# A change to a kernel

A Trainium2 kernel in Tile for eight cores. Each change is traced through the code before it is run; then its result is given, and at the end why.

## The inputs

From the reference program:

~~~python
kernel_name = 'mk_seq_preln_d1_jaxref_r8_dd3721'
_drawn_inputs = setup_float32
def setup_float32(seed: int=0):
    np.random.seed(seed)
    _w = jnp.asarray
    def _L0_attn_setup():
        import jax, jax.numpy as jnp
        import numpy as np
        B, L, D_IN, D_OUT, H, WIN = (1, 256, 128, 128, 16, 64)
        D_H = D_OUT // H
        key = jax.random.key(0)
        ks = jax.random.split(key, 5)
        s = 0.02
        return {'x': jax.random.normal(ks[0], (B, L, D_IN), dtype=jnp.float32), 'Wq': jax.random.normal(ks[1], (D_IN, D_OUT), dtype=jnp.float32) * s, 'Wk': jax.random.normal(ks[2], (D_IN, D_OUT), dtype=jnp.float32) * s, 'Wv': jax.random.normal(ks[3], (D_IN, D_OUT), dtype=jnp.float32) * s, 'Wo': jax.random.normal(ks[4], (D_OUT, D_IN), dtype=jnp.float32) * s}
    _L0_attn_in = _L0_attn_setup()
    def _L0_ffn_setup():
        import jax, jax.numpy as jnp
        import numpy as np
        TOP_K = 2
        CAPACITY_FACTOR = 1.0
        key = jax.random.key(0)
        ks = jax.random.split(key, 4)
        sl, bs, hs, ffn, E = (256, 8, 128, 512, 8)
        x = jax.random.normal(ks[0], (sl, bs, hs), dtype=jnp.float32)
        w_router = jax.random.normal(ks[1], (hs, E), dtype=jnp.float32) * 0.02
        w1 = jax.random.normal(ks[2], (E, hs, ffn), dtype=jnp.float32) * 0.02
        w2 = jax.random.normal(ks[3], (E, ffn, hs), dtype=jnp.float32) * 0.02
        bias = jnp.zeros((1, 1, hs), dtype=jnp.float32)
        return {'x': x, 'w_router': w_router, 'w1': w1, 'w2': w2, 'bias': bias}
    _L0_ffn_in = _L0_ffn_setup()
    _d = {'L0_attn_x': _L0_attn_in['x'], 'L0_attn_Wq': _L0_attn_in['Wq'], 'L0_attn_Wk': _L0_attn_in['Wk'], 'L0_attn_Wv': _L0_attn_in['Wv'], 'L0_attn_Wo': _L0_attn_in['Wo'], 'L0_ffn_w_router': _L0_ffn_in['w_router'], 'L0_ffn_w1': _L0_ffn_in['w1'], 'L0_ffn_w2': _L0_ffn_in['w2'], 'L0_ffn_bias': _L0_ffn_in['bias']}
    _x0 = _d['L0_attn_x']
    _d['L0_attn_x'] = jax.random.normal(jax.random.fold_in(jax.random.key(0), 1), (8, 1024, 128), dtype=_x0.dtype)
    del _x0
    return _d
def setup_float32(seed=0):
    import zlib
    import numpy as np
    out = dict(_drawn_inputs(seed))
    spreads = {'L0_ffn_bias': (0.0, 0.1)}
    factors = {'L0_attn_Wq': 8.0,
     'L0_attn_Wk': 8.0,
     'L0_attn_Wv': 8.0,
     'L0_attn_Wo': 7.971,
     'L0_ffn_w_router': 5.303,
     'L0_ffn_w1': 4.756,
     'L0_ffn_w2': 4.689}
    for name, (base, spread) in spreads.items():
        noise = np.random.default_rng([zlib.crc32(name.encode()), seed]).standard_normal(out[name].shape)
        drawn = base * np.exp(spread * noise) if base else spread * noise
        out[name] = jnp.asarray(drawn.astype(out[name].dtype))
    for name, factor in factors.items():
        out[name] = (out[name] * factor).astype(out[name].dtype)
    return out
def setup_inputs():
    return {k: jnp.asarray(v).astype(jnp.bfloat16) for k, v in setup_float32(0).items()}
~~~

## The kernel

This version passes the check below. Lines that stand in the diff are not repeated here, as marked.

~~~python
import ml_dtypes
import numpy as np
import concourse.bass as bass
from concourse import mybir
F32 = mybir.dt.float32
BF16 = mybir.dt.bfloat16
F16 = mybir.dt.float16
ALU = mybir.AluOpType
AF = mybir.ActivationFunctionType
AX = mybir.AxisListType
CORES = ("core_a", "core_b", "hbm")
SSCALE = 2.0**-16
def input_shard_spec():
    return {"L0_attn_x": (CORES, None, None)}
def _consts():
    p = np.arange(128)
    s = p // 32
    i = p % 32
    ident = np.eye(128)
    selT = (i[:, None] == i[None, :]).astype(np.float32)
    c = np.arange(96)
    age = c[None, :] - i[:, None]
    tri = np.where((age >= 0) & (age < 64), 0.0, -30000.0)
    tri4 = np.tile(tri, (1, 4))
    hm = np.repeat(((p // 8) % 4)[:, None] == np.arange(4)[None, :], 32, axis=1)
    vm = np.repeat(s[:, None] == np.arange(4)[None, :], 8, axis=1)
    ca = np.concatenate([ident, selT, tri4, hm, vm], 1).astype(np.float16)
    iota = np.tile((1000 + np.tile(np.arange(64), 8))[None, :], (128, 1))
    lstrict = (p[:, None] < p[None, :]).astype(np.float32)
    cb = np.concatenate([lstrict, iota], 1).astype(np.float16)
    tb = np.tile(-1e-6 * np.arange(8), (128, 2))
    cf = tb.astype(np.float32)
    sones = (((np.arange(32) // 8)[None, :] == s[:, None]) * SSCALE).astype(ml_dtypes.bfloat16)
    lt = np.repeat((np.arange(8)[None, :] < np.arange(8)[:, None]), 8, axis=1)
    return ca, cb, cf, sones, lt.astype(np.float32)
def kernel(tc, ins, outs):
    nc = tc.nc
    x, out = ins["L0_attn_x"], outs[0]
    pid = nc.sync.partition_id()
    ca_d, cb_d, cf_d, so_d, lt_d = [nc.inline_tensor(a, name=f"cst{k}") for k, a in enumerate(_consts())]
    Q = range(4)
    with (
        tc.tile_pool(name="w", bufs=1) as wp,
        tc.tile_pool(name="act", bufs=1) as ap,
        tc.tile_pool(name="tmp", bufs=2) as tp,
        tc.tile_pool(name="psb", bufs=2, space=bass.MemoryType.PSUM) as pb,
        tc.tile_pool(name="psa", bufs=2, space=bass.MemoryType.PSUM) as pa,
        tc.tile_pool(name="pss", bufs=2, space=bass.MemoryType.PSUM) as pss,
    ):
        big = lambda: pb.tile([128, 2, 512], F32, name="big")
        accb = lambda: pa.tile([128, 512], F32, name="accb")
        sm = lambda: pss.tile([128, 512], F32, name="sm")
        sm16 = lambda: pss.tile([128, 1024], F16, name="sm16", tag="sm")
        xv = x[0].rearrange("(q p c) d -> p q c d", q=4, c=2)
        xs = [ap.tile([128, 2, 128], BF16, name=f"xs{q}") for q in Q]
        ca = wp.tile([128, 800], F16, name="ca")
        cf = wp.tile([128, 16], F32, name="cf")
        cb = wp.tile([128, 640], F16, name="cb")
        sones = wp.tile([128, 32], BF16, name="sones")
        wqkv = [wp.tile([128, 128], BF16, name=f"wqkv{k}") for k in range(4)]
        wr = wp.tile([128, 8], BF16, name="wr")
        bias = wp.tile([128, 128], BF16, name="bias")
        lt = wp.tile([128, 64], F32, name="lt")
        w1 = wp.tile([128, 8, 512], BF16, name="w1")
        w2 = wp.tile([128, 8, 4, 128], BF16, name="w2")
        nc.sync.dma_start(out=xs[0][:], in_=xv[:, 0])
        nc.scalar.dma_start(out=ca[:, 0:128], in_=ca_d[:, 0:128])
        nc.sync.dma_start(out=xs[1][:], in_=xv[:, 1])
        nc.scalar.dma_start(out=wqkv[0][:], in_=ins["L0_attn_Wq"][:, :])
        nc.sync.dma_start(out=wqkv[1][:], in_=ins["L0_attn_Wk"][:, :])
        nc.scalar.preload_act_table_set("natural_log_exp_and_others")
        nc.sync.dma_start(out=wqkv[2][:], in_=ins["L0_attn_Wv"][:, :])
        nc.sync.dma_start(out=ca[:, 128:800], in_=ca_d[:, 128:800])
        nc.sync.dma_start(out=xs[2][:], in_=xv[:, 2])
        nc.sync.dma_start(out=xs[3][:], in_=xv[:, 3])
        nc.sync.dma_start(out=sones[:], in_=so_d[:, :])
        nc.sync.dma_start(out=wqkv[3][:], in_=ins["L0_attn_Wo"][:, :])
        nc.sync.dma_start(out=wr[:], in_=ins["L0_ffn_w_router"][:, :])
        nc.sync.dma_start(out=cf[:], in_=cf_d[:, :])
        nc.sync.dma_start(out=cb[:], in_=cb_d[:, :])
        nc.sync.dma_start(out=bias[:], in_=ins["L0_ffn_bias"][0].broadcast_to([128, 128]))
        nc.sync.dma_start(out=lt[:], in_=lt_d[bass.ds(pid, 1), :].broadcast_to([128, 64]))
        for e2 in range(2):
            es = slice(4 * e2, 4 * e2 + 4)
            nc.sync.dma_start(out=w1[:, es], in_=ins["L0_ffn_w1"][es].rearrange("e h f -> h e f"))
        for e2 in range(2):
            es = slice(4 * e2, 4 * e2 + 4)
            nc.sync.dma_start(out=w2[:, es], in_=ins["L0_ffn_w2"][es].rearrange("e (f c) h -> f e c h", c=4))
        ident, selT, tri4 = ca[:, 0:128], ca[:, 128:256], ca[:, 256:640]
        hm = ca[:, 640:768].rearrange("p (s i) -> p s i", s=4)
        vm = ca[:, 768:800].rearrange("p (s d) -> p s d", s=4)
        lstrict, iota = cb[:, 0:128], cb[:, 128:640]
        ones = wp.tile([128, 128], F16, name="ones")
        mhalf = wp.tile([128, 2], F32, name="mhalf")
        nc.gpsimd.memset(mhalf[:], -0.5)
# ... lines 96 to 251 stand in the diff
                nc.vector.max(out=m8[:, q, c], in_=lg[:, q, c])
# ... lines 253 to 263 stand in the diff
                out=OH[q][:], in0=qv[:].unsqueeze(3).broadcast_to([128, 2, 8, 64]),
                in1=iota.rearrange("p (e j) -> p e j", e=8).unsqueeze(1).broadcast_to([128, 2, 8, 64]), op=ALU.is_equal,
            )
# ... lines 267 to 281 stand in the diff
                    rv, lstrict, sel[:, :, c : c + 1].broadcast_to(sh), start=(c == 0), stop=False, skip_group_check=True
                )
            nc.tensor.matmul(rv[:, :, 1], ident, sel[:, :, 0], start=False, stop=False, skip_group_check=True)
            for q in range(3):
                for c in range(2):
                    nc.tensor.matmul(
                        rps[:, 16 * (q + 1) : 64], ones[:],
# ... lines 289 to 305 stand in the diff
            nc.vector.reciprocal(out=se[:], in_=se[:])
# ... lines 307 to 313 stand in the diff
            nc.vector.tensor_reduce(out=base[:], in_=cm[:].rearrange("p r e -> p e r"), axis=AX.X, op=ALU.add)
            rk = tp.tile([128, 8, 8], F32, name="rk")
            nc.vector.tensor_tensor(
                out=rk[:], in0=rks[:].rearrange("p (a e) -> p a e", e=8),
                in1=base[:].unsqueeze(1).broadcast_to([128, 8, 8]), op=ALU.add,
            )
            nc.vector.scalar_tensor_tensor(
                out=W16[:].rearrange("p q c e -> p (q c) e"), in0=rk[:], scalar=2047.5, in1=ex[:],
                op0=ALU.is_lt, op1=ALU.mult,
# ... lines 323 to 361 stand in the diff
                    nc.tensor.matmul(
                        ps[64 * c : 64 * c + 64, e : e + 1], OH[q][:, c, e], W16[:, q, c, e : e + 1],
                        start=True, stop=True,
# ... lines 365 to 387 stand in the diff
                out=mine[q][:].rearrange("p (c d) -> p c d", c=2), in0=ops[:, :, 0:128], in1=x2[q][:], op=ALU.add
            )
        def ship(q, cc, sem):
            inc = cc.remote_dma_broadcast_einops(every[q][:], mine[q][:], remote_sem=sem, repeat="R p f -> S p R f")
            cc.wait_inc(sem, inc, acquire=[every[q][:]])
# ... lines 393 to 418 stand in the diff
~~~

## The check

Each version is built for the chip and then run in the instruction-level simulator with its race detector on. The run must end, and the outputs must be finite and agree with the reference within bounds. A version can fail by a data race, a semaphore race, a deadlock, NaN or inf, wrong values, a read of memory that it has not written, or a refusal by the build. The simulator fills memory that was never written with NaN and refuses most reads of bytes that still belong to an earlier tile. Tile gives a tile its slot at its first write; tiles of one tag take their slots in the order in which the code first writes them, while other ready work may be reordered; a deadlock over slots is found when the kernel is built. The race detector takes semaphore waits and drains, with what follows from them, as order. Queue order serves between TensorE's matmuls and transposes, except in the row-tile case below; on another engine it does not order a compute instruction's write after an earlier compute instruction's read, whatever the distance. It also counts as data races, when nothing orders them, two engines on one PSUM bank and 32-partition quadrant, reads included; two matmuls from different row tiles of one tiling mode into one bank and quadrant; and two Pool instructions in which different Q7 cores both read or both write the same 16 partitions, the cores being counted from each operand's start partition. A wait on an engine's compute instruction covers its earlier compute instructions. Most reads of SBUF or PSUM bytes last written under another tensor's name are refused, padding included.

## Change 1, to the kernel above

~~~diff
--- before.py
+++ after.py
@@ -96,156 +96,177 @@
         eps = wp.tile([128, 1], F32, name="eps")
         nc.vector.memset(eps[:], 1e-5)
         nc.vector.memset(ones[:], 1.0)
-        def layernorm(src, dst, on_act):
-            st = tp.tile([128, 2, 6], F32, name="st")
-            mv = tp.tile([128, 2, 2], F32, name="mv")
+        def bn(src):
+            st = tp.tile([128, 2, 6], F32, name="st", bufs=4)
+            mv = tp.tile([128, 2, 2], F32, name="mv", bufs=8)
             for c in range(2):
                 nc.vector.bn_stats(out=st[:, c], in_=src[:, c])
+            for c in range(2):
                 nc.vector.bn_aggr(out=mv[:, c], in_=st[:, c])
-            rstd = tp.tile([128, 2], F32, name="rstd")
-            if on_act:
-                nc.scalar.activation(rstd[:], mv[:, :, 1], AF.Ln, bias=eps[:])
-                nc.scalar.activation(rstd[:], rstd[:], AF.Exp, scale=-0.5)
-            else:
-                nc.gpsimd.tensor_scalar(out=rstd[:], in0=mv[:, :, 1], scalar1=1e-5, scalar2=None, op0=ALU.add)
-                nc.gpsimd.tensor_tensor(out=rstd[:], in0=rstd[:], in1=mhalf[:], op=ALU.pow)
+            return mv
+        def rstd_act(mv):
+            r = tp.tile([128, 2], F32, name="rstd", bufs=8)
+            nc.scalar.activation(r[:], mv[:, :, 1], AF.Ln, bias=eps[:])
+            nc.scalar.activation(r[:], r[:], AF.Exp, scale=-0.5)
+            return r
+        def rstd_pool(mv):
+            r = tp.tile([128, 2], F32, name="rstd", bufs=8)
+            nc.gpsimd.tensor_scalar(out=r[:], in0=mv[:, :, 1], scalar1=1e-5, scalar2=None, op0=ALU.add)
+            nc.gpsimd.tensor_tensor(out=r[:], in0=r[:], in1=mhalf[:], op=ALU.pow)
+            return r
+        def normalize(src, dst, mv, r):
             for c in range(2):
                 nc.vector.tensor_scalar(
-                    out=dst[:, c], in0=src[:, c], scalar1=mv[:, c, 0:1], scalar2=rstd[:, c : c + 1],
+                    out=dst[:, c], in0=src[:, c], scalar1=mv[:, c, 0:1], scalar2=r[:, c : c + 1],
                     op0=ALU.subtract, op1=ALU.mult,
                 )
         qT = [ap.tile([128, 320], F16, name=f"qT{q}") for q in Q]
         kx = [ap.tile([128, 8, 4, 32], F16, name=f"kx{q}") for q in Q]
         vx = [ap.tile([128, 8, 4, 4, 8], F16, name=f"vx{q}") for q in Q]
+        kT = [ap.tile([128, 256], F16, name=f"kT{q}") for q in Q]
+        vc = [ap.tile([128, 8, 4, 8], F16, name=f"vc{q}") for q in Q]
+        xnT = [ap.tile([128, 256], F16, name=f"xnT{q}") for q in Q]
         nc.gpsimd.memset(qT[3][:, 256:320], 0.0)
-        def head(q):
-            xn = tp.tile([128, 2, 128], F16, name="xn")
-            layernorm(xs[q], xn, True)
-            xt_ps = sm16()
-            for c in range(2):
-                nc.tensor.transpose(xt_ps[:, c * 128 : (c + 1) * 128], xn[:, c], ident)
-            xnT = tp.tile([128, 256], F16, name="xnT")
+        S = {}
+        def h_bn(q):
+            S["mv", q] = bn(xs[q])
+            S["r", q] = rstd_act(S["mv", q])
+        def h_norm(q):
+            xn = tp.tile([128, 2, 128], F16, name="xn", bufs=3)
+            normalize(xs[q], xn, S["mv", q], S["r", q])
+            ps = sm16()
+            for c in range(2):
+                nc.tensor.transpose(ps[:, c * 128 : (c + 1) * 128], xn[:, c], ident)
+            S["hps", q] = ps
+        def h_qk(q):
             nc.vector.tensor_copy(
-                out=xnT[:].rearrange("p (t c) -> p c t", c=2),
-                in_=xt_ps[:, 0:256].rearrange("p (c t) -> p c t", c=2),
+                out=xnT[q][:].rearrange("p (t c) -> p c t", c=2),
+                in_=S["hps", q][:, 0:256].rearrange("p (c t) -> p c t", c=2),
             )
             ps = sm()
-            nc.tensor.matmul(ps[:, 0:256], wqkv[0][:], xnT[:], start=True, stop=True)
-            nc.tensor.matmul(ps[:, 256:512], wqkv[1][:], xnT[:], start=True, stop=True)
-            kT = tp.tile([128, 256], F16, name="kT")
+            nc.tensor.matmul(ps[:, 0:256], wqkv[0][:], xnT[q][:], start=True, stop=True)
+            nc.tensor.matmul(ps[:, 256:512], wqkv[1][:], xnT[q][:], start=True, stop=True)
+            nc.scalar.copy(kT[q][:], ps[:, 256:512])
             nc.scalar.copy(qT[q][:, 0:256], ps[:, 0:256])
-            nc.scalar.copy(kT[:], ps[:, 256:512])
             if q:
                 nc.gpsimd.tensor_copy(out=qT[q - 1][:, 256:320], in_=qT[q][:, 0:64])
-            nc.vector.tensor_tensor(
-                out=kx[q][:], in0=kT[:].rearrange("p (b i) -> p b i", i=32).unsqueeze(2).broadcast_to([128, 8, 4, 32]),
+        def h_kx(q):
+            nc.vector.tensor_tensor(
+                out=kx[q][:],
+                in0=kT[q][:].rearrange("p (b i) -> p b i", i=32).unsqueeze(2).broadcast_to([128, 8, 4, 32]),
                 in1=hm.unsqueeze(1).broadcast_to([128, 8, 4, 32]), op=ALU.mult,
             )
+        def h_v(q):
             ps = sm()
             for b in range(8):
                 for s in range(4):
                     nc.tensor.matmul(
-                        ps[32 * s : 32 * s + 32, 32 * b : 32 * b + 32], xnT[:, 32 * b : 32 * b + 32],
+                        ps[32 * s : 32 * s + 32, 32 * b : 32 * b + 32], xnT[q][:, 32 * b : 32 * b + 32],
                         wqkv[2][:].rearrange("p (g s d) -> p g s d", g=4, s=4)[:, :, s], start=True, stop=True,
                     )
-            vc = tp.tile([128, 8, 4, 8], F16, name="vc")
-            nc.scalar.copy(vc[:].rearrange("p b g d -> p (b g d)"), ps[:, 0:256])
+            nc.scalar.copy(vc[q][:].rearrange("p b g d -> p (b g d)"), ps[:, 0:256])
+        def h_vx(q):
             sh = [128, 32, 4, 8]
             nc.vector.tensor_tensor(
                 out=vx[q][:].rearrange("p b g s d -> p (b g) s d"),
-                in0=vc[:].rearrange("p b g d -> p (b g) d").unsqueeze(2).broadcast_to(sh),
+                in0=vc[q][:].rearrange("p b g d -> p (b g) d").unsqueeze(2).broadcast_to(sh),
                 in1=vm.unsqueeze(1).broadcast_to(sh), op=ALU.mult,
             )
         acc = [None] * 4
         first = [0] * 4
         tri2 = tri4.rearrange("p (j k c) -> p j k c", j=4, k=3)[:, :, 0:3:2]
-        def attn(q):
-            for u in range(2):
-                if q + u == 0:
-                    acc[0] = accb()
-                if u == 1 and q < 3:
-                    acc[q + 1] = accb()
-                ps = [big(), big()]
+        quads = [slice(32 * g, 32 * g + 32) for g in range(4)]
+        def sc(G):
+            q, u = divmod(G, 2)
+            ps = [big(), big()]
+            for g in range(4):
+                nc.tensor.matmul(
+                    ps[g // 2][:, g % 2, 0:384].rearrange("p (j k c) -> p j k c", j=4, k=3)[:, :, 0:3:2],
+                    selT[quads[g]], tri2[quads[g]], start=True, stop=False, skip_group_check=True,
+                )
+            for j in range(4):
+                b = 4 * u + j
                 for g in range(4):
-                    r = slice(32 * g, 32 * g + 32)
-                    nc.tensor.matmul(
-                        ps[g // 2][:, g % 2, 0:384].rearrange("p (j k c) -> p j k c", j=4, k=3)[:, :, 0:3:2],
-                        selT[r], tri2[r], start=True, stop=False, skip_group_check=True,
-                    )
-                for j in range(4):
-                    b = 4 * u + j
-                    for g in range(4):
-                        r = slice(32 * g, 32 * g + 32)
-                        nc.tensor.matmul(
-                            ps[g // 2][:, g % 2, j * 96 : (j + 1) * 96], kx[q][r, b].rearrange("p s i -> p (s i)"),
-                            qT[q][r, b * 32 : b * 32 + 96], start=False, stop=True, skip_group_check=True,
-                        )
-                Ps = []
-                for gp in range(2):
-                    P = tp.tile([128, 2, 384], BF16, name="P", bufs=6)
-                    nc.scalar.activation(P[:], ps[gp][:, :, 0:384], AF.Exp, scale=8.0**-0.5)
-                    Ps.append(P)
-                for j in range(4):
-                    b = 4 * u + j
-                    gb = 8 * q + b
-                    for qq in (q, q + 1):
-                        lo, hi = max(32 * gb, 256 * qq), min(32 * gb + 96, 256 * qq + 256)
-                        if lo >= hi or qq > 3:
-                            continue
-                        for k in range(2):
-                            for g in range(4):
-                                r = slice(32 * g, 32 * g + 32)
-                                lhsT = vx[q][:, b, g].rearrange("p s d -> p (s d)") if k == 0 else sones[:]
-                                oo = k * 256 - 256 * qq
-                                nc.tensor.matmul(
-                                    acc[qq][r, lo + oo : hi + oo], lhsT,
-                                    Ps[g // 2][:, g % 2, j * 96 + lo - 32 * gb : j * 96 + hi - 32 * gb],
-                                    start=(first[qq] < 4), stop=False, skip_group_check=True,
-                                )
-                                first[qq] += 1
-        order = mybir.DependencyInfo(mybir.DependencyClass.NoSync, mybir.DependencyReason.DATA)
-        pre_gelu = []
+                    nc.tensor.matmul(
+                        ps[g // 2][:, g % 2, j * 96 : (j + 1) * 96], kx[q][quads[g], b].rearrange("p s i -> p (s i)"),
+                        qT[q][quads[g], b * 32 : b * 32 + 96], start=False, stop=True, skip_group_check=True,
+                    )
+            Ps = []
+            for gp in range(2):
+                P = tp.tile([128, 2, 384], BF16, name="P", bufs=6)
+                nc.scalar.activation(P[:], ps[gp][:, :, 0:384], AF.Exp, scale=8.0**-0.5)
+                Ps.append(P)
+            S["P", G] = Ps
+        def pv(G):
+            q, u = divmod(G, 2)
+            Ps = S["P", G]
+            if G == 0:
+                acc[0] = accb()
+            if u == 1 and q < 3:
+                acc[q + 1] = accb()
+            for j in range(4):
+                b = 4 * u + j
+                gb = 8 * q + b
+                for qq in (q, q + 1):
+                    lo, hi = max(32 * gb, 256 * qq), min(32 * gb + 96, 256 * qq + 256)
+                    if lo >= hi or qq > 3:
+                        continue
+                    for k in range(2):
+                        for g in range(4):
+                            lhsT = vx[q][:, b, g].rearrange("p s d -> p (s d)") if k == 0 else sones[:]
+                            oo = k * 256 - 256 * qq
+                            nc.tensor.matmul(
+                                acc[qq][quads[g], lo + oo : hi + oo], lhsT,
+                                Ps[g // 2][:, g % 2, j * 96 + lo - 32 * gb : j * 96 + hi - 32 * gb],
+                                start=(first[qq] < 4), stop=False, skip_group_check=True,
+                            )
+                            first[qq] += 1
         x2 = [ap.tile([128, 2, 128], F32, name=f"x2{q}") for q in Q]
         xf = [ap.tile([128, 2, 128], F16, name=f"xf{q}") for q in Q]
         sel = ap.tile([128, 4, 2, 8], F16, name="sel")
         lg = ap.tile([128, 4, 2, 8], F32, name="lg")
         m8 = ap.tile([128, 4, 2, 8], F32, name="m8")
         OH = [ap.tile([128, 2, 8, 64], F16, name=f"OH{q}") for q in Q]
-        def post(q):
+        def p_ctx(q):
             ls = tp.tile([128, 256], F32, name="ls")
             nc.scalar.activation(ls[:], acc[q][:, 256:512], AF.Ln)
-            last_exp = nc.scalar.activation(ls[:], ls[:], AF.Exp, scale=-1.0)
-            if q == 3:
-                pre = nc.scalar.preload_act_table_set("gelu_apprx_tanh_and_others")
-                tc.add_manual_dep(pre.ins, last_exp.ins.name, order, reason="table order")
-                pre_gelu.append(pre.ins.name)
-            ctx = tp.tile([128, 256], F16, name="ctx")
+            nc.scalar.activation(ls[:], ls[:], AF.Exp, scale=-1.0)
+            ctx = ap.tile([128, 256], F16, name=f"ctx{q}")
             nc.vector.scalar_tensor_tensor(
                 out=ctx[:], in0=acc[q][:, 0:256], scalar=SSCALE, in1=ls[:], op0=ALU.mult, op1=ALU.mult
             )
+            S["ctx", q] = ctx
+        def p_res(q):
             ps = sm()
+            S["pps", q] = ps
             for c in range(2):
                 nc.tensor.matmul(
-                    ps[:, c * 128 : c * 128 + 128], ctx[:].rearrange("p (t c) -> p c t", c=2)[:, c], wqkv[3][:],
+                    ps[:, c * 128 : c * 128 + 128], S["ctx", q][:].rearrange("p (t c) -> p c t", c=2)[:, c], wqkv[3][:],
                     start=True, stop=True,
                 )
             nc.vector.tensor_tensor(
                 out=x2[q][:], in0=ps[:, 0:256].rearrange("p (c d) -> p c d", c=2), in1=xs[q][:], op=ALU.add
             )
-            layernorm(x2[q], xf[q], False)
+            S["mv2", q] = bn(x2[q])
+            S["r2", q] = rstd_pool(S["mv2", q])
+        def p_norm(q):
+            normalize(x2[q], xf[q], S["mv2", q], S["r2", q])
             nc.gpsimd.tensor_tensor(
                 out=x2[q][:], in0=x2[q][:], in1=bias[:].unsqueeze(1).broadcast_to([128, 2, 128]), op=ALU.add
             )
-            xt_ps = ps[:, 256:384].bitcast(F16)
+            xt_ps = S["pps", q][:, 256:384].bitcast(F16)
             for c in range(2):
                 nc.tensor.transpose(xt_ps[:, c * 128 : (c + 1) * 128], xf[q][:, c], ident)
+        def p_rt(q):
+            ps = S["pps", q]
             xfT = tp.tile([128, 256], F16, name="xfT")
-            nc.vector.tensor_copy(out=xfT[:], in_=xt_ps[:, 0:256])
-            ps = ps[:, 384:512]
-            for c in range(2):
-                nc.tensor.matmul(ps[:, c * 8 : c * 8 + 8], xfT[:, c * 128 : (c + 1) * 128], wr[:], start=True, stop=True)
-            nc.vector.tensor_tensor(
-                out=lg[:, q], in0=ps[:, 0:16].rearrange("p (c e) -> p c e", c=2),
+            nc.vector.tensor_copy(out=xfT[:], in_=ps[:, 256:384].bitcast(F16))
+            for c in range(2):
+                nc.tensor.matmul(
+                    ps[:, 384 + c * 8 : 392 + c * 8], xfT[:, c * 128 : (c + 1) * 128], wr[:], start=True, stop=True
+                )
+            nc.vector.tensor_tensor(
+                out=lg[:, q], in0=ps[:, 384:400].rearrange("p (c e) -> p c e", c=2),
                 in1=cf[:].rearrange("p (c e) -> p c e", c=2), op=ALU.add,
             )
             for c in range(2):
@@ -253,11 +274,14 @@
             nc.vector.tensor_tensor(
                 out=sel[:, q], in0=lg[:, q], in1=m8[:, q, :, 1:2].broadcast_to([128, 2, 8]), op=ALU.is_ge
             )
-            ps = ps[:, 64:128]
-            nc.tensor.matmul(ps[:, 0:16], lstrict, sel[:, q].rearrange("p c e -> p (c e)"), start=True, stop=True)
+            nc.tensor.matmul(
+                ps[:, 448:464], lstrict, sel[:, q].rearrange("p c e -> p (c e)"), start=True, stop=True
+            )
+        def p_oh(q):
+            ps = S["pps", q]
             qv = tp.tile([128, 2, 8], F16, name="qv")
             nc.vector.scalar_tensor_tensor(
-                out=qv[:], in0=sel[:, q], scalar=1000.0, in1=ps[:, 0:16].rearrange("p (c e) -> p c e", c=2),
+                out=qv[:], in0=sel[:, q], scalar=1000.0, in1=ps[:, 448:464].rearrange("p (c e) -> p c e", c=2),
                 op0=ALU.mult, op1=ALU.add,
             )
             nc.vector.tensor_tensor(
@@ -267,15 +291,17 @@
         W16 = ap.tile([128, 4, 2, 8], F16, name="W16")
         ct = ap.tile([128, 8], F32, name="ct")
         cts = ap.tile([128, 8, 8], F32, name="cts")
-        def ranks(cc, recv):
+        rks = ap.tile([128, 64], F32, name="rks")
+        ex = ap.tile([128, 8, 8], F32, name="rex")
+        def r_send(cc, recv):
             sh = [128, 4, 2, 8]
             cps = sm()
             nc.tensor.matmul(cps[:, 0:64], ones[:], sel[:].rearrange("p q c e -> p (q c e)"), start=True, stop=True)
             nc.vector.tensor_reduce(
                 out=ct[:], in_=cps[:, 0:64].rearrange("p (a e) -> p e a", e=8), axis=AX.X, op=ALU.add
             )
-            inc = cc.remote_dma_broadcast_einops(cts[:], ct[:], remote_sem=recv, repeat="R p f -> S p R f")
-            rps = cps[:, 128:192]
+            S["inc"] = cc.remote_dma_broadcast_einops(cts[:], ct[:], remote_sem=recv, repeat="R p f -> S p R f")
+            rps = sm()
             rv = rps[:, 0:64].rearrange("p (q c e) -> p q c e", q=4, c=2)
             for c in range(2):
                 nc.tensor.matmul(
@@ -289,17 +315,16 @@
                         sel[:, q, c : c + 1].broadcast_to([128, 2 * (3 - q), 8]),
                         start=False, stop=False, skip_group_check=True,
                     )
-            rks = ap.tile([128, 64], F32, name="rks")
             nc.vector.tensor_copy(out=rks[:], in_=rps[:, 0:64])
+        def r_soft():
             l3 = lg[:].rearrange("p q c e -> p (q c) e")
             m3 = m8[:].rearrange("p q c e -> p (q c) e")
             d = tp.tile([128, 8, 8], F32, name="rd")
             nc.vector.tensor_tensor(out=d[:], in0=l3, in1=m3[:, :, 0:1].broadcast_to([128, 8, 8]), op=ALU.subtract)
             t = tp.tile([128, 8, 8], F32, name="rt")
-            nc.scalar.activation(t[:], d[:], AF.Tanh, scale=0.5)
+            tanh = nc.scalar.activation(t[:], d[:], AF.Tanh, scale=0.5)
             nc.vector.tensor_scalar(out=d[:], in0=t[:], scalar1=-1.0, scalar2=1.0, op0=ALU.mult, op1=ALU.add)
             nc.vector.reciprocal(out=d[:], in_=d[:])
-            ex = tp.tile([128, 8, 8], F32, name="rex")
             nc.vector.scalar_tensor_tensor(out=ex[:], in0=t[:], scalar=1.0, in1=d[:], op0=ALU.add, op1=ALU.mult)
             se = tp.tile([128, 8], F32, name="se")
             nc.vector.tensor_reduce(out=se[:], in_=ex[:], axis=AX.X, op=ALU.add)
@@ -307,7 +332,8 @@
             s3 = sel[:].rearrange("p q c e -> p (q c) e")
             nc.vector.tensor_tensor(out=ex[:], in0=ex[:], in1=se[:].unsqueeze(2).broadcast_to([128, 8, 8]), op=ALU.mult)
             nc.vector.tensor_tensor(out=ex[:], in0=ex[:], in1=s3, op=ALU.mult)
-            cc.wait_inc(recv, inc, acquire=[cts[:]])
+        def r_valid(cc, recv):
+            cc.wait_inc(recv, S["inc"], acquire=[cts[:]])
             cm = tp.tile([128, 8, 8], F32, name="cm")
             nc.vector.tensor_tensor(out=cm[:], in0=cts[:], in1=lt[:].rearrange("p (a b) -> p a b", a=8), op=ALU.mult)
             base = tp.tile([128, 8], F32, name="base")
@@ -323,39 +349,37 @@
             )
         mine = [ap.tile([128, 256], BF16, name=f"mine{q}") for q in Q]
         every = [ap.tile([128, 8, 256], BF16, name=f"every{q}") for q in Q]
-        hTs, OHTs = {}, {}
-        def front(q):
+        def f_gather(q):
             xg = tp.tile([128, 8, 2, 64], F16, name="xg")
-            for c in range(2):
-                ps = sm()
+            S["xg", q] = xg
+            ps = big()
+            for c in range(2):
                 nc.tensor.matmul(
-                    ps[:], xf[q][:, c], OH[q][:, c].rearrange("p e j -> p (e j)"), start=True, stop=True
+                    ps[:, c], xf[q][:, c], OH[q][:, c].rearrange("p e j -> p (e j)"), start=True, stop=True
                 )
-                nc.scalar.copy(xg[:, :, c], ps[:].rearrange("p (e j) -> p e j", e=8))
-            hT = []
-            for e2 in range(4):
-                ps = big()
-                for ee in range(2):
-                    e = 2 * e2 + ee
-                    for f in range(4):
-                        nc.tensor.matmul(
-                            ps[:, ee, f * 128 : f * 128 + 128], w1[:, e].rearrange("p (f c) -> p c f", c=4)[:, f],
-                            xg[:, e].rearrange("p c j -> p (c j)"), start=True, stop=True,
-                        )
-                h = tp.tile([128, 2, 4, 128], BF16, name="hT", bufs=12)
-                gelu = nc.scalar.activation(h[:].rearrange("p a f s -> p a (f s)"), ps[:], AF.Gelu_apprx_tanh)
-                tc.add_manual_dep(gelu.ins, pre_gelu[0], order, reason="table order")
-                hT.append(h)
-            hTs[q] = hT
+            nc.scalar.copy(xg[:].rearrange("p e c j -> p c e j"), ps[:].rearrange("p c (e j) -> p c e j", e=8))
+        def f_up(q, e2):
+            ps = big()
+            for ee in range(2):
+                e = 2 * e2 + ee
+                for f in range(4):
+                    nc.tensor.matmul(
+                        ps[:, ee, f * 128 : f * 128 + 128], w1[:, e].rearrange("p (f c) -> p c f", c=4)[:, f],
+                        S["xg", q][:, e].rearrange("p c j -> p (c j)"), start=True, stop=True,
+                    )
+            h = tp.tile([128, 2, 4, 128], BF16, name="hT", bufs=10)
+            nc.scalar.activation(h[:].rearrange("p a f s -> p a (f s)"), ps[:], AF.Gelu_apprx_tanh)
+            S["h", q, e2] = h
+        def f_oht(q):
             tps = sm16()
             for e in range(8):
                 for c in range(2):
                     nc.tensor.transpose(tps[64 * c : 64 * c + 64, 128 * e : 128 * e + 128], OH[q][:, c, e], ident)
-            OHT = tp.tile([128, 8, 128], F16, name="OHT", bufs=4)
-            nc.scalar.copy(OHT[:].rearrange("p e t -> p (e t)"), tps[:])
-            OHTs[q] = OHT
-        def back(q):
-            hT, OHT = hTs[q], OHTs[q]
+            OHT = tp.tile([128, 8, 128], F16, name="OHT")
+            nc.vector.tensor_copy(out=OHT[:].rearrange("p e t -> p (e t)"), in_=tps[:])
+            S["OHT", q] = OHT
+            S["ys", q] = tp.tile([128, 8, 128], F16, name="ys")
+        def f_ws(q):
             ps = sm()
             for e in range(8):
                 for c in range(2):
@@ -365,23 +389,29 @@
                     )
             ws = tp.tile([128, 8], F32, name="ws")
             nc.vector.tensor_copy(out=ws[:], in_=ps[:, 0:8])
-            ys = tp.tile([128, 8, 128], F16, name="ys")
-            for e4 in range(2):
-                yps = accb()
-                yv = yps[:].rearrange("p (e d) -> p e d", e=4)
-                for ee in range(4):
-                    e = 4 * e4 + ee
-                    for f in range(4):
-                        nc.tensor.matmul(yv[:, ee], hT[e // 2][:, e % 2, f], w2[:, e, f], start=(f == 0), stop=(f == 3))
-                nc.vector.tensor_tensor(
-                    out=ys[:, 4 * e4 : 4 * e4 + 4], in0=yv,
-                    in1=ws[:, 4 * e4 : 4 * e4 + 4].unsqueeze(2).broadcast_to([128, 4, 128]), op=ALU.mult,
-                )
+            S["ws", q] = ws
+        def f_down(q, e2):
+            if e2 % 2 == 0:
+                S["y", q] = accb()
+            yv = S["y", q][:].rearrange("p (e d) -> p e d", e=4)
+            for ee in range(2):
+                e = 2 * e2 + ee
+                for f in range(4):
+                    nc.tensor.matmul(
+                        yv[:, e % 4], S["h", q, e2][:, ee, f], w2[:, e, f], start=(f == 0), stop=(f == 3)
+                    )
+        def f_ys(q, e4):
+            yv = S["y", q][:].rearrange("p (e d) -> p e d", e=4)
+            nc.vector.tensor_tensor(
+                out=S["ys", q][:, 4 * e4 : 4 * e4 + 4], in0=yv,
+                in1=S["ws", q][:, 4 * e4 : 4 * e4 + 4].unsqueeze(2).broadcast_to([128, 4, 128]), op=ALU.mult,
+            )
+        def f_comb(q):
             ops = big()
             for e in range(8):
                 for c in range(2):
                     nc.tensor.matmul(
-                        ops[:, c, 0:128], OHT[64 * c : 64 * c + 64, e], ys[64 * c : 64 * c + 64, e],
+                        ops[:, c, 0:128], S["OHT", q][64 * c : 64 * c + 64, e], S["ys", q][64 * c : 64 * c + 64, e],
                         start=(e == 0), stop=(e == 7),
                     )
             nc.vector.tensor_tensor(
@@ -393,26 +423,108 @@
             nc.sync.dma_start(
                 out=out[:, 256 * q : 256 * q + 256, :].rearrange("r (p c) d -> p r (c d)", c=2), in_=every[q][:]
             )
+        ET = mybir.EngineType
         with tc.collective(
             replica_groups=[list(range(8))], shared_outs=[cts[:]] + [e[:] for e in every], sems=5
-        ) as cc:
-            head(0)
-            head(1)
-            attn(0)
-            head(2)
-            attn(1)
-            head(3)
-            post(0)
-            attn(2)
-            post(1)
-            attn(3)
-            post(2)
-            post(3)
-            front(0)
-            front(1)
-            ranks(cc, cc.sems[0])
+        ) as cc, tc.manual_schedule(engines={ET.PE, ET.Activation, ET.DVE}):
+            h_bn(0)
+            h_bn(1)
+            h_norm(0)
+            h_qk(0)
+            h_norm(1)
+            h_kx(0)
+            h_v(0)
+            h_qk(1)
+            sc(0)
+            h_vx(0)
+            h_kx(1)
+            h_v(1)
+            h_bn(2)
+            h_bn(3)
+            h_norm(2)
+            sc(1)
+            pv(0)
+            h_vx(1)
+            h_qk(2)
+            sc(2)
+            pv(1)
+            h_kx(2)
+            h_v(2)
+            h_norm(3)
+            p_ctx(0)
+            sc(3)
+            pv(2)
+            h_vx(2)
+            h_qk(3)
+            p_res(0)
+            sc(4)
+            pv(3)
+            h_kx(3)
+            h_v(3)
+            p_ctx(1)
+            p_norm(0)
+            sc(5)
+            pv(4)
+            h_vx(3)
+            p_rt(0)
+            p_res(1)
+            sc(6)
+            pv(5)
+            p_ctx(2)
+            p_oh(0)
+            p_norm(1)
+            sc(7)
+            pv(6)
+            p_res(2)
+            p_rt(1)
+            f_gather(0)
+            pv(7)
+            p_ctx(3)
+            nc.scalar.preload_act_table_set("gelu_apprx_tanh_and_others")
+            p_oh(1)
+            p_norm(2)
+            p_res(3)
+            f_up(0, 0)
+            p_rt(2)
+            f_up(0, 1)
+            p_norm(3)
+            f_up(0, 2)
+            p_rt(3)
+            r_send(cc, cc.sems[0])
+            f_up(0, 3)
+            f_gather(1)
+            r_soft()
+            f_oht(0)
+            p_oh(2)
+            p_oh(3)
+            for e2 in range(4):
+                f_up(1, e2)
+                if e2 == 1:
+                    f_down(0, 0)
+                    f_down(0, 1)
+            f_gather(2)
+            r_valid(cc, cc.sems[0])
             for q in Q:
-                back(q)
+                f_ws(q)
+                f_ys(q, 0)
+                if q < 2:
+                    f_up(q + 2, 0)
+                f_down(q, 2)
+                if q < 2:
+                    f_up(q + 2, 1)
+                f_down(q, 3)
+                f_ys(q, 1)
+                if q < 3:
+                    f_oht(q + 1)
+                if q < 2:
+                    f_up(q + 2, 2)
+                if q < 3:
+                    f_down(q + 1, 0)
+                if q < 2:
+                    f_up(q + 2, 3)
+                f_comb(q)
+                if q < 3:
+                    f_down(q + 1, 1)
+                if q == 0:
+                    f_gather(3)
                 ship(q, cc, cc.sems[1 + q])
-                if q < 2:
-                    front(q + 2)
~~~

### Trace

1. Hunks in order.
 - `layernorm` is split into `bn`, `rstd_act`, `rstd_pool` and `normalize`, with st at 4 bufs and mv and rstd at 8.
 - `head` becomes `h_bn`, `h_norm`, `h_qk`, `h_kx`, `h_v` and `h_vx`. kT, vc and xnT become per-q tiles in `act`; PSUM comes from tag sm.
 - `attn` becomes `sc` (tag big, tag P) and `pv` (tag accb).
 - `post` becomes `p_ctx`, `p_res`, `p_norm`, `p_rt` and `p_oh`. One sm tile per q is kept in `S["pps", q]`, at columns 0:256, 256:384, 384:400 and 448:464.
 - `ranks` becomes `r_send`, `r_soft` and `r_valid`. rps was a slice of cps and is now its own `sm()`.
 - `front` and `back` become the `f_*` pieces. The gather uses one big tile, hT has 10 bufs, OHT is copied by DVE, and OHT falls to 2 bufs.
 - The table-order dependencies go, and the body runs under `tc.manual_schedule(engines={ET.PE, ET.Activation, ET.DVE})` with a written order.

2. Layer norm pieces. `bn` writes st[:, 0], st[:, 1] and then aggregates both. mv is held from `h_bn(q)` to `h_norm(q)`; at most four mv and four r are live early, under 8 bufs. With mv2 and r2 added, `p_res(q)` to `p_norm(q)` overlaps by one or two. That is closed by `bufs=8`. xn at 3 bufs: each is released by its two transposes, so nothing later in the order is needed.

3. Do the score tiles find their qT tails? `sc(1)` has q=0, u=1, and b=7 reads `qT[0][..., 224:320]`; columns 256:320 come from the Pool copy in `h_qk(1)`, which stands before `sc(0)`. `sc(3)` needs `h_qk(2)`, listed before `sc(2)`. `sc(5)` needs `h_qk(3)`, listed before `sc(4)`. `sc(7)` reads the zeros of `nc.gpsimd.memset(qT[3][:, 256:320], 0.0)`. All are written first.

4. Tag big, two slots. `sc(G)` takes both, and its two Exp activations on ACT release them inside the same call. `f_gather(0)` follows `sc(7)`, and its release is the ACT copy of xg. `f_up` and `f_comb` release through Gelu and the DVE add. None waits on a later call.

5. Tag accb, two slots. acc[0] is written at `pv(0)` and acc[1] at `pv(1)`. acc[2] at `pv(3)` needs acc[0] released, and `p_ctx(0)` stands before `sc(3)`. acc[3] at `pv(5)` needs acc[1]; `p_ctx(1)` stands before `sc(5)`. `f_down(0, 0)` needs acc[2], read last in `p_ctx(2)`, which is earlier. For q=0, `f_ys(q, 0)` comes before `f_down(q, 2)` replaces `S["y", q]`. This order holds.

6. hT: (0,0..3) and (1,0..3) make eight, (2,0) and (2,1) make ten. The eleventh, (2,2), needs (0,0), read in `f_down(0, 0)`, which was listed during the f_up(1) loop. Good.

7. Tag sm, two slots, `name="psss"` aside: the pool is `tc.tile_pool(name="pss", bufs=2, ...)`, and sm16 carries `tag="sm"` too. (Correction: the pool name is "pss".) First writes in order: `h_norm(0)`, `h_qk(0)`, `h_norm(1)`, `h_v(0)`, `h_qk(1)`, `h_v(1)`, `h_norm(2)`, `h_qk(2)`, `h_v(2)`, `h_norm(3)`, `h_qk(3)`, `p_res(0)`, `h_v(3)`, `p_res(1)`, `p_res(2)`, `p_res(3)`, then `r_send` twice. Up to `h_qk(3)` each tile's readers stand before the write two places on; for example `h_qk(3)`'s DVE copy frees `h_norm(3)`'s tile before `p_res(0)`.

8. How long does a pps tile live? Its first write is the projection matmul in `p_res(q)`. Its last read is in `p_oh(q)`: `in1=ps[:, 448:464].rearrange(...)`, on DVE. So pps0 is held until `p_oh(0)`. `p_res(1)` comes before `p_oh(0)`, but `h_v(3)`'s tile was freed by its ACT copy, so a free slot serves it. `p_res(2)` follows `p_oh(0)`, which frees pps0. `p_res(3)` follows `p_oh(1)`, which frees pps1. From there both slots hold pps2 and pps3.

9. Is either freed before `r_send`? The list after `p_res(3)` is `f_up(0, 0)`, `p_rt(2)`, `f_up(0, 1)`, `p_norm(3)`, `f_up(0, 2)`, `p_rt(3)`, `r_send(...)`, `f_up(0, 3)`, `f_gather(1)`, `r_soft()`, `f_oht(0)`, `p_oh(2)`, `p_oh(3)`. Neither `p_oh(2)` nor `p_oh(3)` has run. `r_send` begins with `cps = sm()` and a PE matmul into cps: a third live tile on two slots.

10. Can `p_oh(2)` run ahead on DVE? Inside `r_send`, DVE executes `tensor_reduce(out=ct[:], in_=cps[:, 0:64]...)` and later `tensor_copy(out=rks[:], in_=rps[:, 0:64])`; both stand before `p_oh(2)`'s `scalar_tensor_tensor` in program order. DVE is named in the manual schedule, whose call hands the order of PE, ACT and DVE to the code. So cps waits for a slot, the slot waits for `p_oh(2)` on DVE, and that waits behind the reduce which reads cps. The cycle closes. The same shape recurs with `rps = sm()` and with `f_oht(0)`'s sm16, both listed before `p_oh(2)`.

11. Would the old code have met this? There `post(q)` ran its qv read in the same call as its `sm()`, so pps was released by the time `ranks` took cps, and no manual order bound DVE. The split is what lengthens the life.

12. Remaining places. `r_valid` has its wait on `recv` with `S["inc"]` from `r_send`, and ex and rks are moved to `act` so they outlive their calls. OHT and ys at 2 bufs: `f_oht(q+1)` comes before `f_comb(q)`, so two are live at most. The Gelu preload sits after `p_ctx(3)`'s Exp in ACT order. DVE reading fp16 PSUM into OHT is legal, since reads of any dtype are allowed at element alignment. `f_gather` writes each c into its own bank of the big tile. No operand is refused.

13. Weighing. The sm cycle does not depend on timing: two slots, both held by pps2 and pps3, with a third first write ahead of their last reads on an ordered engine. It would be found when the kernel is built, before any simulated race or value. The only doubt is whether `manual_schedule` binds DVE strictly; its name and the explicit order argue that it does. The forecast is a deadlock over the slots of tag sm at `r_send`.

Verdict before the run: it deadlocks (chance of passing: 5 in 100).

### Result

The version deadlocked.

~~~text
concourse.bass_interp.DeadlockException: Deadlock detected!
Tile sm_1136 (needed by I-1137, InstMatmult from kernel.py::299) is waiting for a slot of tag 'sm' (without tag= or offset=, a tile's tag is its name) of pool 'pss' (bufs=2); all of that tag's slots are held by sm_1067, sm_994.
If the tiles on a line above must be live at the same time, raise bufs= for their tag or give some of them another tag.
Core 0, ins I-1138, InstTensorReduce from kernel.py::300 deadlocked waiting for instruction I-1137, InstMatmult from kernel.py::299 to complete in instruction I-1138
Core 0, ins I-1139, InstRemoteDMABroadcastHostgenTriggerAnt from kernel.py::303 deadlocked waiting for instruction I-1138, InstTensorReduce from kernel.py::300 to complete in instruction I-1139
Core 0, ins I-1141, InstMatmult from kernel.py::307 deadlocked waiting for instruction I-1137, InstMatmult from kernel.py::299 to start in instruction I-1141
Core 0, ins I-1142, InstMatmult from kernel.py::307 deadlocked waiting for instruction I-1141, InstMatmult from kernel.py::307 to start in instruction I-1142
Core 0, ins I-1142, InstMatmult from kernel.py::307 deadlocked waiting for instruction I-1137, InstMatmult from kernel.py::299 to start in instruction I-1142
Core 0, ins I-1143, InstMatmult from kernel.py::310 deadlocked waiting for instruction I-1142, InstMatmult from kernel.py::307 to start in instruction I-1143
Core 0, ins I-1143, InstMatmult from kernel.py::310 deadlocked waiting for instruction I-1137, InstMatmult from kernel.py::299 to start in instruction I-1143
Core 0, ins I-1144, InstMatmult from kernel.py::313 deadlocked waiting for instruction I-1142, InstMatmult from kernel.py::307 to start in instruction I-1144
Core 0, ins I-1144, InstMatmult from kernel.py::313 deadlocked waiting for instruction I-1143, InstMatmult from kernel.py::310 to start in instruction I-1144
Core 0, ins I-1144, InstMatmult from kernel.py::313 deadlocked waiting for instructi
~~~

## Trying a fix

Step 10 found this cycle. I-1137 at line 299 is the matmul into cps, I-1138 at line 300 the reduce that `p_oh(2)` stands behind; sm_994 and sm_1067 are pps2 and pps3. The message is cut. Both `p_oh` calls must precede `r_send`.

~~~diff
--- before.py
+++ after.py
@@ -491,4 +491,6 @@
             f_up(0, 2)
             p_rt(3)
+            p_oh(2)
+            p_oh(3)
             r_send(cc, cc.sems[0])
             f_up(0, 3)
@@ -496,6 +498,4 @@
             r_soft()
             f_oht(0)
-            p_oh(2)
-            p_oh(3)
             for e2 in range(4):
                 f_up(1, e2)
~~~

`p_oh(2)` and `p_oh(3)` need only `p_rt(2)` and `p_rt(3)`, so both pps slots are free before cps, rps and the tile of `f_oht(0)`. Later sm tiles are read within their own calls. The recount finds no other cycle: ten hT, two accb, two big, two xg and two OHT slots suffice. A race or build refusal that the deadlock hid remains the main risk. Chance of passing: 88 in 100.

The patched version passed the check.

The run confirms that this order builds and computes rightly; the patched version was not run on a chip. It cures the fault. "Both `p_oh` calls must precede `r_send`" is false by the code: `p_oh(2)` alone would free a slot, which `cps`, `rps` and `f_oht(0)` could take in turn; that was not run. Given up: both OH builds now precede the count reduce on DVE, and the send waits for that reduce. No other place needs mending.

## Why change 1 failed

At a new first write a tag may have no more live tiles than `bufs`, the new one counted, unless a holder's release can come first, without waiting for that write through data or through the orders that the engines keep. The counts are in the code; that `manual_schedule` keeps DVE's written order is read from the call and borne out by the deadlock. In the first kernel, `post(q)` made its `qv` read in the call that opened the tile, ahead of `ranks`.

On a chip. The build stops while the instructions are being ordered, so no program exists and nothing reaches a chip.

The trace in hindsight. The forecast was right: steps 8, 9 and 10 decide it and hold. Two details are false, and neither bears on the verdict. Step 12 says that `rks` is moved to `act`, but the first kernel already had `rks = ap.tile(...)`; only `ex` changes pool. Step 2 says that `p_res(q)` to `p_norm(q)` "overlaps by one or two", but each `p_norm(q)` stands before `p_res(q+1)`. Step 13's doubt, whether `manual_schedule` binds DVE strictly, is answered by the result, since a freely reordered `p_oh(2)` could have released a slot. The recurrences at `rps` and `f_oht(0)` that step 10 names rest on the same two holders, so the patched version removes them too.

To carry over. When a change splits a function into pieces and fixes the engine order by hand, list for each tag the first write and last use of every tile in that order. Where a new first write would make more than `bufs` tiles live, check that the last use of some holder can run without waiting, through data or through its engine's order, for that write.
